# Start-up of the fused FFN, norm and rotate kernel: order of the first loads, PE warm-up, and division of the first weight splits between Pool and Vector

A Trainium2 kernel in raw Bass, reviewed for correctness before it was run.

## The reference

~~~python
import numpy as np
import jax
import jax.numpy as jnp
def _softmax(x, axis=-1):
    return jax.nn.softmax(x, axis=axis)
def _gelu(x):
    return jax.nn.gelu(x, approximate=True)
def _silu(x):
    return jax.nn.silu(x)
def _sigmoid(x):
    return jax.nn.sigmoid(x)
def _layernorm(x, axis=-1, eps=1e-05):
    m = jnp.mean(x, axis=axis, keepdims=True)
    v = jnp.var(x, axis=axis, keepdims=True)
    return (x - m) / jnp.sqrt(v + eps)
def _scatter_add(tgt, idx, src, axis=0):
    return tgt.at[idx].add(src)
def _segment_sum(src, seg, n):
    return jax.ops.segment_sum(src, seg, n)
kernel_name = 'mk_cond_seq_d2_seqx_r2_3e7d89'
def setup_inputs(seed: int=0):
    np.random.seed(seed)
    _w = jnp.asarray
    def _rec_inputs():
        import jax
        import jax.numpy as jnp
        _rk = jax.random.key(seed)
        x = -0.0002928 + 1 * jax.random.normal(jax.random.fold_in(_rk, 1), (2, 2048, 512), jnp.float32)
        _lenS = 2048 - jax.random.randint(jax.random.fold_in(_rk, 7), (2,), 0, max(1, 2048 // 4) + 1, jnp.int32)
        _lenS2 = 2048 - jax.random.randint(jax.random.fold_in(_rk, 8), (2,), 0, max(1, 2048 // 4) + 1, jnp.int32)
        itok_B_0_7 = jax.random.randint(jax.random.fold_in(_rk, 11), (2,), 0, 8, jnp.int32)
        condB_theta = jax.random.uniform(jax.random.fold_in(_rk, 12), (2,), jnp.float32, 0.0, 0.983423)
        condB_phi = jax.random.uniform(jax.random.fold_in(_rk, 13), (2,), jnp.float32, 0.0, 0.961312)
        return (x, itok_B_0_7, condB_theta, condB_phi)
    x, itok_B_0_7, condB_theta, condB_phi = _rec_inputs()
    def _L0_cond_setup():
        import jax, jax.numpy as jnp
        import numpy as np
        E, H, I = (8, 512, 2048)
        B, S = (4, 512)
        LN_EPS = 1e-12
        key = jax.random.key(seed)
        ks = jax.random.split(key, 8)
        x = jax.random.normal(ks[0], (B, S, H), dtype=jnp.float32)
        expert_idx = jax.random.randint(ks[1], (B,), 0, E, dtype=jnp.int64)
        Wi = jax.random.normal(ks[2], (E, H, I), dtype=jnp.float32) * 0.02
        bi = jnp.zeros((E, I), dtype=jnp.float32)
        Wo = jax.random.normal(ks[3], (E, I, H), dtype=jnp.float32) * 0.02
        bo = jnp.zeros((E, H), dtype=jnp.float32)
        gamma = jnp.ones((E, H), dtype=jnp.float32)
        beta = jnp.zeros((E, H), dtype=jnp.float32)
        return {'input_tensor': x, 'expert_idx': expert_idx, 'Wi': Wi, 'bi': bi, 'Wo': Wo, 'bo': bo, 'gamma': gamma, 'beta': beta}
    _L0_cond_all = _L0_cond_setup()
    _L0_cond_in = {k: v for k, v in _L0_cond_all.items() if k in ('Wi', 'bi', 'Wo', 'bo', 'gamma', 'beta')}
    del _L0_cond_all
    def _L1_cond_setup():
        import jax, jax.numpy as jnp
        import numpy as np
        key = jax.random.key(seed)
        k1, k2, k3 = jax.random.split(key, 3)
        B, N, D = (16, 2048, 512)
        embeddings = jax.random.normal(k1, (B, N, D), dtype=jnp.float32)
        theta = jax.random.uniform(k2, (B,), dtype=jnp.float32)
        phi = jax.random.uniform(k3, (B,), dtype=jnp.float32)
        return {'embeddings': embeddings, 'theta': theta, 'phi': phi}
    _L1_cond_all = _L1_cond_setup()
    _L1_cond_in = {k: v for k, v in _L1_cond_all.items() if k in ()}
    del _L1_cond_all
    return {'x': x, 'itok_B_0_7': itok_B_0_7, 'condB_theta': condB_theta, 'condB_phi': condB_phi, 'L0_cond_Wi': _L0_cond_in['Wi'], 'L0_cond_bi': _L0_cond_in['bi'], 'L0_cond_Wo': _L0_cond_in['Wo'], 'L0_cond_bo': _L0_cond_in['bo'], 'L0_cond_gamma': _L0_cond_in['gamma'], 'L0_cond_beta': _L0_cond_in['beta']}
def reference(x, itok_B_0_7, condB_theta, condB_phi, L0_cond_Wi, L0_cond_bi, L0_cond_Wo, L0_cond_bo, L0_cond_gamma, L0_cond_beta):
    import jax
    import jax.numpy as jnp
    def _L0_cond_ref(input_tensor, expert_idx, Wi, bi, Wo, bo, gamma, beta):
        import jax, jax.numpy as jnp
        import numpy as np
        E, H, I = (8, 512, 2048)
        B, S = (4, 512)
        LN_EPS = 1e-12
        Wi_b = Wi[expert_idx]
        bi_b = bi[expert_idx]
        Wo_b = Wo[expert_idx]
        bo_b = bo[expert_idx]
        g_b = gamma[expert_idx]
        be_b = beta[expert_idx]
        h = jax.nn.gelu(jnp.einsum('bsh,bhi->bsi', input_tensor, Wi_b) + bi_b[:, None, :], approximate=False)
        o = jnp.einsum('bsi,bih->bsh', h, Wo_b) + bo_b[:, None, :]
        r = o + input_tensor
        mu = jnp.mean(r, axis=-1, keepdims=True)
        var = jnp.mean(jnp.square(r - mu), axis=-1, keepdims=True)
        y = (r - mu) * jax.lax.rsqrt(var + LN_EPS)
        return y * g_b[:, None, :] + be_b[:, None, :]
    def _L1_cond_ref(embeddings, theta, phi):
        import jax, jax.numpy as jnp
        import numpy as np
        B, N, D = embeddings.shape
        e = embeddings.reshape(B, N, D // 4, 4)
        ct = jnp.cos(theta)[:, None, None]
        st = jnp.sin(theta)[:, None, None]
        cp = jnp.cos(phi)[:, None, None]
        sp = jnp.sin(phi)[:, None, None]
        x0, x1, x2, x3 = (e[..., 0], e[..., 1], e[..., 2], e[..., 3])
        out = jnp.stack([x0 * ct + x1 * st, -x0 * st + x1 * ct, x2 * cp + x3 * sp, -x2 * sp + x3 * cp], axis=-1)
        return out.reshape(B, N, D)
    x = _L0_cond_ref(x, itok_B_0_7, L0_cond_Wi, L0_cond_bi, L0_cond_Wo, L0_cond_bo, L0_cond_gamma, L0_cond_beta)
    x = _L1_cond_ref(x, condB_theta, condB_phi)
    return x
_drawn_inputs = setup_inputs
def setup_inputs(seed=0):
    import zlib
    import numpy as np
    out = dict(_drawn_inputs(seed))
    spreads = {'L0_cond_bi': (0.0, 0.1),
     'L0_cond_bo': (0.0, 0.1),
     'L0_cond_gamma': (1.0, 0.2),
     'L0_cond_beta': (0.0, 0.1)}
    factors = {}
    for name, (base, spread) in spreads.items():
        noise = np.random.default_rng([zlib.crc32(name.encode()), seed]).standard_normal(out[name].shape)
        drawn = base * np.exp(spread * noise) if base else spread * noise
        out[name] = jnp.asarray(drawn.astype(out[name].dtype))
    for name, factor in factors.items():
        out[name] = (out[name] * factor).astype(out[name].dtype)
    return out
~~~

## The kernel before

This version passed the check below.

~~~python
from contextlib import ExitStack
import concourse.bass as bass
from concourse import mybir
P = 128
F32 = mybir.dt.float32
F32R = mybir.dt.float32r
I32 = mybir.dt.int32
ALU = mybir.AluOpType
ACT = mybir.ActivationFunctionType
LN_EPS = 1e-12
INV_TWO_PI = 0.15915494309189535
TWO_PI_PARTS = (6.28125, 0.0019350051879882812, 3.0199159819567e-07)
ROUND_TO_INT = 12582912.0
PI_BELOW = 3.1415925
RSQRT_GUESS = 0x5F3759DF
NEWTON_STEPS = 3
class Count:
    def __init__(self, base=0):
        self.base, self.n = base, 0
    def next(self):
        self.n += 1
        return self.base + self.n
def build_ffn_norm_rotate(nc, x, itok, theta, phi, Wi, bi, Wo, bo, gamma, beta, out):
    B, S, H = x.shape
    E, _, I = Wi.shape
    RB = 512
    NT = RB // P
    NK = H // P
    NC = I // P
    NB = B * S // RB
    BB = S // RB
    Q = 32
    NG = P // Q
    TRIPLE = 3
    FIRST_SPLITS = 3
    HALVES = (slice(0, H // 2), slice(H // 2, H))
    assert (B, BB, NK, NT, NC) == (2, 4, 4, 4, 16)
    x_rows = x.rearrange("b (g t p) h -> (b g) p t h", p=P, t=NT)
    out_rows = out.rearrange("b (g t p) h -> (b g) p t h", p=P, t=NT)
    x_squares = x.rearrange("b (g m i) (G f) -> (b g) G i m f", i=Q, m=RB // Q, G=NG)
    itok_row = itok.rearrange("(a n) -> a n", a=1)
    theta_row = theta.rearrange("(a n) -> a n", a=1)
    phi_row = phi.rearrange("(a n) -> a n", a=1)
    with ExitStack() as ctx:
        def sb(name, shape, dt=F32):
            return ctx.enter_context(nc.sbuf_tensor(name, shape, dt))
        def sem(name):
            return ctx.enter_context(nc.semaphore(name))
        wi_hi = sb("wi_hi", [P, NK, I], F32R)
        wi_lo = sb("wi_lo", [P, NK, I], F32R)
        wo_hi = sb("wo_hi", [P, NC, H], F32R)
        wo_lo = sb("wo_lo", [P, NC, H], F32R)
        wi_raw = sb("wi_raw", [P, 2, NK, P])
        wo_raw = sb("wo_raw", [P, 2, H])
        rows = sb("rows", [P, 2, NT, H])
        x_sq = sb("x_sq", [P, RB // Q, P])
        xT_hi = sb("xT_hi", [P, NK, RB], F32R)
        xT_lo = sb("xT_lo", [P, NK, RB], F32R)
        hT_hi = sb("hT_hi", [P, 2, RB], F32R)
        hT_lo = sb("hT_lo", [P, 2, RB], F32R)
        bo_sb = sb("bo_sb", [P, B, H])
        gain_direct = sb("gain_direct", [P, B, H])
        gain_cross = sb("gain_cross", [P, B, H])
        shift = sb("shift", [P, B, H])
        shift_cross = sb("shift_cross", [P, H])
        cross_part = sb("cross_part", [P, H])
        identity = sb("identity", [P, P])
        bi_rows = sb("bi_rows", [B * NC, P])
        bi_cols = sb("bi_cols", [P, B * NC])
        angle = sb("angle", [P, 2 * B])
        turns = sb("turns", [P, 2 * B])
        turns_part = sb("turns_part", [P, 2 * B])
        sine = sb("sine", [P, 2 * B])
        minus_sine = sb("minus_sine", [P, 2 * B])
        half_sine = sb("half_sine", [P, 2 * B])
        cosine = sb("cosine", [P, 2 * B])
        stats = sb("stats", [P, NT + 1, 6])
        mean_var = sb("mean_var", [P, NT, 2])
        var = sb("var", [P, NT])
        minus_half_var = sb("minus_half_var", [P, NT])
        half_bits = sb("half_bits", [P, NT], I32)
        rstd = sb("rstd", [P, NT])
        newton = sb("newton", [P, NT])
        gelu_warm = sb("gelu_warm", [P, 1])
        acc = [ctx.enter_context(nc.psum_tensor(f"acc{t}", [P, H], F32)) for t in range(NT)]
        h_ps = [ctx.enter_context(nc.psum_tensor(f"h_ps{i}", [P, RB], F32)) for i in range(2)]
        tr_ps = [ctx.enter_context(nc.psum_tensor(f"tr_ps{i}", [P, RB], F32)) for i in range(2)]
        xT_banks = [tr_ps[k % 2] for k in range(NK)]
        xT_banks_of_first = [tr_ps[0], tr_ps[1], acc[2], acc[3]]
        half_banks = [tr_ps[0], acc[NT - 1]]
        wi_in = [sem(f"wi_in{i}") for i in range(2)]
        wo_in = [sem(f"wo_in{i}") for i in range(2)]
        rows_in = sem("rows_in")
        squares_in = sem("squares_in")
        bi_in, angle_in = sem("bi_in"), sem("angle_in")
        param_in = [sem(f"param_in{b}") for b in range(B)]
        stored = sem("stored")
        bi_transposed = sem("bi_transposed")
        s1_done = sem("s1_done")
        xT_used = sem("xT_used")
        s2_done = sem("s2_done")
        acc_done = sem("acc_done")
        xT_hi_ready = sem("xT_hi_ready")
        h_act_ready = sem("h_act_ready")
        w_hi_ready = sem("w_hi_ready")
        sine_ready = sem("sine_ready")
        transposed = sem("transposed")
        xT_lo_ready = sem("xT_lo_ready")
        h_lo_ready = sem("h_lo_ready")
        wi_ready = sem("wi_ready")
        wo_ready = sem("wo_ready")
        acc_free = sem("acc_free")
        norm_step = sem("norm_step")
        out_ready = sem("out_ready")
        bi_ready = sem("bi_ready")
        identity_cleared = sem("identity_cleared")
        identity_ready = sem("identity_ready")
        prep_step = sem("prep_step")
        params_ready = sem("params_ready")
        angle_ready = sem("angle_ready")
        rows_bo_ready = sem("rows_bo_ready")
        block = ctx.enter_context(nc.Block())
        def tiles_of(ap):
            return ap.rearrange("p (t r) -> p t r", t=NT)
        def pairs(ap):
            return ap.rearrange("p (q two) -> p q two", two=2)
        def swapped(ap):
            return pairs(ap)[:, :, ::-1]
        def load_wi(eng, expert, q):
            if q >= 2:
                eng.wait_ge(wi_ready, q - 1)
            cols = slice(q % NC * P, (q % NC + 1) * P)
            for G in range(NG):
                eng.dma_start(wi_raw[G * Q:(G + 1) * Q, q % 2], Wi[bass.ds(expert, 1), G * P:(G + 1) * P, cols]
                              .rearrange("e (k j) n -> j (e k) n", j=Q)).then_inc(wi_in[q % 2], 16)
        @block.sync
        def _(sp):
            def load_wo(q):
                if q >= 2:
                    sp.wait_ge(wo_ready, q - 1)
                sp.dma_start(wo_raw[:, q % 2], Wo[bass.ds(experts[q // NC], 1), q % NC * P:(q % NC + 1) * P, :]
                             .rearrange("e p n -> (e p) n")).then_inc(wo_in[q % 2], 16)
            def load_squares(g):
                if g > 0:
                    sp.wait_ge(transposed, NK * g)
                for G in range(NG):
                    sp.dma_start(x_sq[G * Q:(G + 1) * Q], x_squares[g, G]).then_inc(squares_in, 16)
            def load_rows(g):
                if g > 0:
                    sp.wait_ge(rows_in, 16 * g)
                sp.dma_start(rows[:, g % 2], x_rows[g]).then_inc(rows_in, 16)
            def store(g):
                sp.wait_ge(out_ready, NT * (g + 1))
                sp.dma_start(out_rows[g], rows[:, g % 2]).then_inc(stored, 16)
            def reload(g):
                sp.wait_ge(stored, 16 * (g + 1))
                load_rows(g + 2)
            load_squares(0)
            experts = [sp.value_load(itok_row[0:1, b:b + 1], min_val=0, max_val=E - 1) for b in range(B)]
            for b in range(B):
                sp.dma_start(bi_rows[b * NC:(b + 1) * NC, :], bi[bass.ds(experts[b], 1), :]
                             .rearrange("e (c p) -> (e c) p", p=P)).then_inc(bi_in, 16)
            load_wi(sp, experts[0], 1)
            load_wo(0)
            load_wo(1)
            for q in range(2, NC + 2):
                load_wi(sp, experts[q // NC], q)
                load_wo(q)
                if q == 3:
                    sp.dma_start(angle[:, 0:B], theta_row.to_broadcast([P, B])).then_inc(angle_in, 16)
                    sp.dma_start(angle[:, B:2 * B], phi_row.to_broadcast([P, B])).then_inc(angle_in, 16)
                    load_rows(0)
                if q == 5:
                    load_squares(1)
                if q in (6, 8):
                    b = q // 2 - 3
                    for src, dst in ((bo, bo_sb), (gamma, gain_direct), (beta, shift)):
                        sp.dma_start(dst[:, b], src[bass.ds(experts[b], 1), :].to_broadcast([P, H]))\
                          .then_inc(param_in[b], 16)
            load_rows(1)
            def run_block(g):
                load_squares(g + 1)
                store(g - 1)
                reload(g - 1)
            for g in range(1, BB - 1):
                run_block(g)
            load_squares(BB)
            for c in range(1, NC):
                if c + 1 < NC:
                    load_wi(sp, experts[1], NC + c + 1)
                if c >= 3:
                    load_wo(NC + c - 1)
                if c == 8:
                    store(BB - 2)
                if c == 10:
                    reload(BB - 2)
            load_wo(2 * NC - 1)
            for g in range(BB, NB - 1):
                run_block(g)
            store(NB - 2)
            last_pieces = [(t, slice(0, H)) for t in range(NT - 1)] + [(NT - 1, cols) for cols in HALVES]
            for i, (t, cols) in enumerate(last_pieces):
                sp.wait_ge(out_ready, NT * (NB - 1) + i + 1)
                sp.dma_start(out_rows[NB - 1, :, t, cols], rows[:, (NB - 1) % 2, t, cols]).then_inc(stored, 16)
            sp.wait_ge(stored, 16 * (NB - 1 + len(last_pieces)))
        @block.tensor
        def _(pe):
            def s1(g, seq, c, first=False):
                pe.wait_ge(wi_ready, NC * seq + c + 1)
                if not (first and c < 2):
                    pe.wait_ge(h_lo_ready, NC * g + c - 1)
                for k in range(NK):
                    if c == 0:
                        pe.wait_ge(xT_lo_ready, NK * g + k + 1)
                    cols = slice(c * P, (c + 1) * P)
                    for n, (w, v) in enumerate(((wi_hi, xT_hi), (wi_hi, xT_lo), (wi_lo, xT_hi))):
                        last = nc.tensor.matmul(h_ps[c % 2][:, :], w[:, k, cols], v[:, k, :],
                                                start=(k == 0 and n == 0), stop=(k == NK - 1 and n == TRIPLE - 1))
                    if c == NC - 1 and k < NK - 1:
                        last.then_inc(xT_used, 1)
                last.then_inc(s1_done, 1)
            def s2(g, seq, c, first=False):
                pe.wait_ge(wo_ready, NC * seq + c + 1)
                pe.wait_ge(h_lo_ready, NC * g + c + 1)
                for t in range(NT):
                    if c == 0 and not first:
                        pe.wait_ge(acc_free, NT * (g - 1) + t + 1)
                    tile = slice(t * P, (t + 1) * P)
                    for n, (v, w) in enumerate(((hT_hi, wo_hi), (hT_hi, wo_lo), (hT_lo, wo_hi))):
                        last = nc.tensor.matmul(acc[t][:, :], v[:, c % 2, tile], w[:, c, :],
                                                start=(c == 0 and n == 0), stop=(c == NC - 1 and n == TRIPLE - 1))
                    if c == NC - 1:
                        last.then_inc(acc_done, 1)
                if c < NC - 1:
                    last.then_inc(s2_done, 1)
            def s2_tile_of_last_block(t, bank, out_cols):
                pe.wait_ge(acc_free, NT * (NB - 2) + t + 1)
                for c in range(NC):
                    if t == 0:
                        pe.wait_ge(h_lo_ready, NC * (NB - 1) + c + 1)
                    cols = slice(c * P, (c + 1) * P)
                    for n, (v, w) in enumerate(((wi_hi, wo_hi), (wi_hi, wo_lo), (wi_lo, wo_hi))):
                        last = nc.tensor.matmul(bank[:, out_cols], v[:, t, cols], w[:, c, out_cols],
                                                start=(c == 0 and n == 0), stop=(c == NC - 1 and n == TRIPLE - 1))
                last.then_inc(acc_done, 1)
            def run_block(g, seq, next_seq, first=False):
                for c in range(NC - 1):
                    s1(g, seq, c + 1, first)
                    s2(g, seq, c, first)
                s1(g + 1, next_seq, 0)
                s2(g, seq, NC - 1, first)
            def first_s1():
                pe.wait_ge(w_hi_ready, 1)
                for n, (w, v) in enumerate(((wi_hi, xT_hi), (wi_lo, xT_hi), (wi_hi, xT_lo))):
                    if n == 1:
                        pe.wait_ge(wi_ready, 1)
                    for k in range(NK):
                        if n == 0:
                            pe.wait_ge(xT_hi_ready, k + 1)
                        elif n == 2:
                            pe.wait_ge(xT_lo_ready, k + 1)
                        last = nc.tensor.matmul(h_ps[0][:, :], w[:, k, 0:P], v[:, k, :], start=(n == 0 and k == 0),
                                                stop=(n == TRIPLE - 1 and k == NK - 1))
                last.then_inc(s1_done, 1)
            pe.wait_ge(identity_ready, 1)
            pe.wait_ge(bi_in, 32)
            nc.tensor.transpose(acc[0][:, 0:B * NC], bi_rows[:, :], identity[0:B * NC, 0:B * NC])\
              .then_inc(bi_transposed, 1)
            first_s1()
            run_block(0, 0, 0, first=True)
            with pe.Fori(1, NB - 1, 1) as g:
                run_block(g, g // BB, (g + 1) // BB)
            for c in range(1, NC):
                s1(NB - 1, B - 1, c)
            for t in range(NT - 1):
                s2_tile_of_last_block(t, acc[t], slice(0, H))
            for bank, out_cols in zip(half_banks, HALVES):
                s2_tile_of_last_block(NT - 1, bank, out_cols)
        @block.scalar
        def _(act):
            def split_wi(b, c):
                q = b * NC + c
                act.wait_ge(wi_in[q % 2], 16 * NG * (q // 2 + 1))
                if b:
                    act.wait_ge(s1_done, NC * (BB - 1) + c + 1)
                nc.scalar.copy(wi_hi[:, :, c * P:(c + 1) * P], wi_raw[:, q % 2]).then_inc(w_hi_ready, 1)
            def split_wo(b, c):
                q = b * NC + c
                act.wait_ge(wo_in[q % 2], 16 * (q // 2 + 1))
                if b:
                    wait_s2(BB - 1, c)
                nc.scalar.copy(wo_hi[:, c, :], wo_raw[:, q % 2]).then_inc(w_hi_ready, 1)
            def wait_s2(g, c):
                if c == NC - 1:
                    act.wait_ge(acc_done, NT * (g + 1))
                else:
                    act.wait_ge(s2_done, (NC - 1) * g + c + 1)
            def gelu(g, c, seq, first=False):
                act.wait_ge(s1_done, NC * g + c + 1)
                if c >= 2:
                    wait_s2(g, c - 2)
                elif not first:
                    wait_s2(g - 1, NC + c - 2)
                bias = bi_cols[:, NC * seq + c:NC * seq + c + 1]
                nc.scalar.activation(hT_hi[:, c % 2, :], h_ps[c % 2][:, :], ACT.Gelu, bias=bias)
                nc.scalar.activation(h_ps[c % 2][:, :], h_ps[c % 2][:, :], ACT.Gelu, bias=bias)\
                  .then_inc(h_act_ready, 1)
            def gelu_of_last_block(c):
                act.wait_ge(s1_done, NC * (NB - 1) + c + 1)
                bias = bi_cols[:, NC * (B - 1) + c:NC * (B - 1) + c + 1]
                nc.scalar.activation(wi_hi[:, :, c * P:(c + 1) * P], tiles_of(h_ps[c % 2][:, :]), ACT.Gelu, bias=bias)
                nc.scalar.activation(h_ps[c % 2][:, :], h_ps[c % 2][:, :], ACT.Gelu, bias=bias)\
                  .then_inc(h_act_ready, 1)
            def xT_hi_parts(g, ks, banks=xT_banks, first=False):
                for k in ks:
                    act.wait_ge(transposed, NK * g + k + 1)
                    if k == NK - 1 and not first:
                        act.wait_ge(s1_done, NC * g)
                    elif not first:
                        act.wait_ge(xT_used, (NK - 1) * (g - 1) + k + 1)
                    nc.scalar.copy(xT_hi[:, k, :], banks[k][:, :]).then_inc(xT_hi_ready, 1)
            def run_block(g, seq, first=False, split=None):
                for c in range(NC):
                    if c == NC - 1:
                        xT_hi_parts(g + 1, (0, 1, 2))
                    gelu(g, c, seq, first)
                    if split is not None:
                        split(c)
                xT_hi_parts(g + 1, (3,))
            def split_own(c):
                if c == NC // 2:
                    act.wait_ge(angle_ready, 1)
                    nc.scalar.activation(sine[:, :], angle[:, :], ACT.Sin)
                    nc.scalar.activation(half_sine[:, :], angle[:, :], ACT.Sin, scale=0.5).then_inc(sine_ready, 1)
                if c + 2 < NC:
                    split_wi(0, c + 2)
                if c + 1 < NC:
                    split_wo(0, c + 1)
            def split_next(c):
                split_wi(1, c)
                if c >= 2:
                    split_wo(1, c - 2)
            def split_rest(c):
                if c in (1, 2):
                    split_wo(1, NC - 3 + c)
            load_wi(act, act.value_load(itok_row[0:1, 0:1], min_val=0, max_val=E - 1), 0)
            act.wait_ge(identity_ready, 1)
            nc.scalar.activation(gelu_warm[:, :], identity[:, 0:1], ACT.Gelu)
            split_wi(0, 0)
            xT_hi_parts(0, range(NK), xT_banks_of_first, first=True)
            split_wi(0, 1)
            split_wo(0, 0)
            act.wait_ge(bi_ready, 1)
            run_block(0, 0, first=True, split=split_own)
            with act.Fori(1, BB - 1, 1) as g:
                run_block(g, 0)
            run_block(BB - 1, 0, split=split_next)
            run_block(BB, 1, split=split_rest)
            with act.Fori(BB + 1, NB - 1, 1) as g:
                run_block(g, 1)
            for c in range(NC):
                gelu_of_last_block(c)
        @block.vector
        def _(dve):
            splits = Count(FIRST_SPLITS)
            def split_wi(b, c):
                dve.wait_ge(w_hi_ready, splits.next())
                cols = slice(c * P, (c + 1) * P)
                nc.vector.tensor_tensor(wi_lo[:, :, cols], wi_raw[:, (b * NC + c) % 2],
                                        wi_hi[:, :, cols].bitcast(F32), ALU.subtract).then_inc(wi_ready, 1)
            def split_wo(b, c):
                dve.wait_ge(w_hi_ready, splits.next())
                nc.vector.tensor_tensor(wo_lo[:, c, :], wo_raw[:, (b * NC + c) % 2],
                                        wo_hi[:, c, :].bitcast(F32), ALU.subtract).then_inc(wo_ready, 1)
            def hT_lo_part(g, c):
                dve.wait_ge(h_act_ready, NC * g + c + 1)
                nc.vector.tensor_tensor(hT_lo[:, c % 2, :], h_ps[c % 2][:, :], hT_hi[:, c % 2, :].bitcast(F32),
                                        ALU.subtract).then_inc(h_lo_ready, 1)
            def hT_lo_part_of_last_block(c):
                dve.wait_ge(h_act_ready, NC * (NB - 1) + c + 1)
                cols = slice(c * P, (c + 1) * P)
                nc.vector.tensor_tensor(wi_lo[:, :, cols], tiles_of(h_ps[c % 2][:, :]), wi_hi[:, :, cols].bitcast(F32),
                                        ALU.subtract).then_inc(h_lo_ready, 1)
            def transpose_squares(g, k, banks=xT_banks, first=False):
                if not first:
                    dve.wait_ge(xT_lo_ready, NK * g + k - 1)
                if k == 0:
                    dve.wait_ge(squares_in, 16 * NG * (g + 1))
                nc.vector.transpose(banks[k][:, :].rearrange("p (m j) -> p m j", j=Q),
                                    x_sq[:, :, k * Q:(k + 1) * Q]).then_inc(transposed, 1)
            def xT_lo_parts(g, ks, banks=xT_banks):
                for k in ks:
                    dve.wait_ge(xT_hi_ready, NK * g + k + 1)
                    nc.vector.tensor_tensor(xT_lo[:, k, :], banks[k][:, :], xT_hi[:, k, :].bitcast(F32),
                                            ALU.subtract).then_inc(xT_lo_ready, 1)
            STEPS = NT + NT + 4 + 3 * NEWTON_STEPS + 3 * NT
            class Norm:
                def __init__(self, g, seq):
                    self.g, self.seq, self.slot = g, seq, g % 2
                    self.step = Count(STEPS * g)
                def tile(self, t):
                    return rows[:, bass.ds(self.slot, 1), t, :].rearrange("p a h -> p (a h)")
                def param(self, table):
                    return table[:, bass.ds(self.seq, 1), :].rearrange("p a h -> p (a h)")
                def link(self, instruction):
                    instruction.then_inc(norm_step, 1)
                    return self.step.next()
                def take_out(self, t):
                    if t == 0:
                        dve.wait_ge(rows_bo_ready, self.g + 1)
                    dve.wait_ge(acc_done, NT * self.g + t + 1)
                    r = self.tile(t)
                    nc.vector.tensor_tensor(r, acc[t][:, :], r, ALU.add).then_inc(acc_free, 1)
                def wait_rows(self, upto=NT):
                    dve.wait_ge(acc_free, NT * self.g + upto)
                def statistics(self, tiles):
                    for t in tiles:
                        self.done = self.link(nc.vector.bn_stats(stats[:, t, :], self.tile(t)))
                def wait_last_step(self):
                    dve.wait_ge(norm_step, self.done)
                def aggregate(self, tiles):
                    for t in tiles:
                        self.done = self.link(nc.vector.bn_aggr(mean_var[:, t, :], stats[:, t, :]))
                def guess(self, tiles):
                    cols = slice(tiles[0], tiles[-1] + 1)
                    self.wait_last_step()
                    self.link(nc.vector.tensor_scalar(minus_half_var[:, cols], mean_var[:, cols, 1], -0.5,
                                                      -0.5 * LN_EPS, ALU.mult, ALU.add))
                    self.done = self.link(nc.vector.tensor_scalar(var[:, cols], mean_var[:, cols, 1], LN_EPS, None,
                                                                  ALU.add))
                    self.wait_last_step()
                    self.done = self.link(nc.vector.tensor_scalar(half_bits[:, cols], var[:, cols].bitcast(I32), 1,
                                                                  None, ALU.logical_shift_right))
                    self.wait_last_step()
                    self.done = self.link(nc.vector.tensor_scalar(rstd[:, cols].bitcast(I32), half_bits[:, cols], -1.0,
                                                                  float(RSQRT_GUESS), ALU.mult, ALU.add))
                def newton_steps(self, tiles):
                    cols = slice(tiles[0], tiles[-1] + 1)
                    y, part = rstd[:, cols], newton[:, cols]
                    for _ in range(NEWTON_STEPS):
                        self.wait_last_step()
                        self.done = self.link(nc.vector.tensor_tensor(part, y, y, ALU.mult))
                        self.wait_last_step()
                        self.done = self.link(nc.vector.tensor_tensor(part, part, minus_half_var[:, cols], ALU.mult))
                        self.wait_last_step()
                        self.done = self.link(nc.vector.scalar_tensor_tensor(out=y, in0=part, scalar=1.5, in1=y,
                                                                             op0=ALU.add, op1=ALU.mult))
                def affine_and_turn(self, t):
                    self.gains(t)
                    self.turn_and_shift(t)
                def gains(self, t):
                    r, mean = self.tile(t), mean_var[:, t, 0:1]
                    if t == 0:
                        dve.wait_ge(params_ready, self.seq + 1)
                    self.wait_last_step()
                    self.link(nc.vector.scalar_tensor_tensor(
                        out=cross_part[:, :], in0=r, scalar=mean, in1=self.param(gain_cross),
                        op0=ALU.subtract, op1=ALU.mult))
                    self.done = self.link(nc.vector.scalar_tensor_tensor(
                        out=r, in0=r, scalar=mean, in1=self.param(gain_direct), op0=ALU.subtract, op1=ALU.mult))
                def turn_and_shift(self, t):
                    r = self.tile(t)
                    self.wait_last_step()
                    self.done = self.link(nc.vector.tensor_tensor(pairs(r), pairs(r), swapped(cross_part[:, :]),
                                                                  ALU.add))
                    self.wait_last_step()
                    nc.vector.scalar_tensor_tensor(
                        out=r, in0=r, scalar=rstd[:, t:t + 1], in1=self.param(shift),
                        op0=ALU.mult, op1=ALU.add).then_inc(out_ready, 1)
            ALL = range(NT)
            def norm_waits(norm, c):
                if c == 1:
                    norm.wait_rows()
                elif c == 2:
                    norm.wait_last_step()
            def norm_slot(norm, c):
                if c == 0:
                    for t in ALL:
                        norm.take_out(t)
                elif c == 1:
                    norm.statistics(ALL)
                elif c == 2:
                    norm.aggregate(ALL)
                    norm.guess(ALL)
                    norm.newton_steps(ALL)
                elif c - 3 < NT:
                    norm.affine_and_turn(c - 3)
            def run_last_block():
                norm = Norm(NB - 2, B - 1)
                for c in range(NC):
                    hT_lo_part_of_last_block(c)
                    if c in (0, 1):
                        norm.take_out(2 * c)
                        norm.take_out(2 * c + 1)
                    elif c in (2, 3):
                        norm.wait_rows(2 * (c - 2) + 2)
                        norm.statistics((2 * (c - 2), 2 * (c - 2) + 1))
                    elif c == 4:
                        norm.wait_last_step()
                        norm.aggregate(ALL)
                        norm.guess(ALL)
                    elif c == 5:
                        norm.newton_steps(ALL)
                    elif c % 2 == 0 and c < 6 + 2 * NT:
                        norm.gains(c // 2 - 3)
                    elif c < 6 + 2 * NT:
                        norm.turn_and_shift((c - 1) // 2 - 3)
            def norm_last_tile(norm, t):
                norm.take_out(t)
                norm.wait_rows(t + 1)
                norm.statistics((t,))
                norm.wait_last_step()
                norm.aggregate((t,))
                norm.guess((t,))
                norm.newton_steps((t,))
                norm.affine_and_turn(t)
            def norm_very_last_tile(norm):
                t, seq = NT - 1, B - 1
                r, mean, rs = norm.tile(t), mean_var[:, t, 0:1], rstd[:, t:t + 1]
                v, half_v = var[:, t:t + 1], minus_half_var[:, t:t + 1]
                for i, (bank, cols) in enumerate(zip(half_banks, HALVES)):
                    dve.wait_ge(acc_done, NT * NB + i)
                    nc.vector.tensor_tensor(r[:, cols], bank[:, cols], r[:, cols], ALU.add).then_inc(acc_free, 1)
                    dve.wait_ge(acc_free, NT * NB + i)
                    done = norm.link(nc.vector.bn_stats(stats[:, t + i, :], r[:, cols]))
                dve.wait_ge(norm_step, done)
                done = norm.link(nc.vector.bn_aggr(mean_var[:, t, :], stats[:, t:t + 2, :]))
                dve.wait_ge(norm_step, done)
                norm.link(nc.vector.tensor_scalar(half_v, mean_var[:, t, 1:2], -0.5, -0.5 * LN_EPS, ALU.mult, ALU.add))
                chain = norm.link(nc.vector.tensor_scalar(v, mean_var[:, t, 1:2], LN_EPS, None, ALU.add))
                norm.link(nc.vector.scalar_tensor_tensor(
                    out=cross_part[:, :], in0=r, scalar=mean, in1=gain_cross[:, seq], op0=ALU.subtract, op1=ALU.mult))
                dve.wait_ge(norm_step, chain)
                chain = norm.link(nc.vector.tensor_scalar(half_bits[:, t:t + 1], v.bitcast(I32), 1, None,
                                                          ALU.logical_shift_right))
                parts = norm.link(nc.vector.scalar_tensor_tensor(
                    out=r, in0=r, scalar=mean, in1=gain_direct[:, seq], op0=ALU.subtract, op1=ALU.mult))
                dve.wait_ge(norm_step, chain)
                chain = norm.link(nc.vector.tensor_scalar(rs.bitcast(I32), half_bits[:, t:t + 1], -1.0,
                                                          float(RSQRT_GUESS), ALU.mult, ALU.add))
                dve.wait_ge(norm_step, parts)
                norm.done = norm.link(nc.vector.tensor_tensor(pairs(r), pairs(r), swapped(cross_part[:, :]), ALU.add))
                norm.newton_steps((t,))
                norm.wait_last_step()
                for cols in HALVES:
                    nc.vector.scalar_tensor_tensor(out=r[:, cols], in0=r[:, cols], scalar=rs,
                                                   in1=shift[:, seq, cols], op0=ALU.mult, op1=ALU.add)\
                      .then_inc(out_ready, 1)
            def run_block(g, last_seq=None, split=None):
                norm = Norm(g - 1, last_seq) if last_seq is not None else None
                for c in range(NC):
                    if c == NC - 1:
                        xT_lo_parts(g + 1, (0,))
                        transpose_squares(g + 1, 2)
                        xT_lo_parts(g + 1, (1,))
                        transpose_squares(g + 1, 3)
                        xT_lo_parts(g + 1, (2,))
                    if norm is not None:
                        norm_waits(norm, c)
                    hT_lo_part(g, c)
                    if split is not None:
                        split(c)
                    if norm is not None:
                        norm_slot(norm, c)
                    if c == NC - 3:
                        transpose_squares(g + 1, 0)
                        transpose_squares(g + 1, 1)
                xT_lo_parts(g + 1, (3,))
            def split_own(c):
                if c + 2 < NC:
                    split_wi(0, c + 2)
                if c + 1 < NC:
                    split_wo(0, c + 1)
            def split_next(c):
                split_wi(1, c)
                if c >= 2:
                    split_wo(1, c - 2)
            def split_rest(c):
                if c in (1, 2):
                    split_wo(1, NC - 3 + c)
            for k in range(NK):
                transpose_squares(0, k, xT_banks_of_first, first=True)
            xT_lo_parts(0, range(NK), xT_banks_of_first)
            dve.wait_ge(bi_transposed, 1)
            nc.vector.tensor_copy(bi_cols[:, :], acc[0][:, 0:B * NC]).then_inc(bi_ready, 1)
            dve.wait_ge(wi_ready, 2)
            dve.wait_ge(wo_ready, 1)
            run_block(0, split=split_own)
            with dve.Fori(1, BB - 1, 1) as g:
                run_block(g, last_seq=0)
            run_block(BB - 1, last_seq=0, split=split_next)
            run_block(BB, last_seq=0, split=split_rest)
            with dve.Fori(BB + 1, NB - 1, 1) as g:
                run_block(g, last_seq=1)
            run_last_block()
            last_norm = Norm(NB - 1, B - 1)
            for t in range(NT - 1):
                norm_last_tile(last_norm, t)
            norm_very_last_tile(last_norm)
        @block.gpsimd
        def _(pool):
            nc.gpsimd.memset(identity[:, :], 0.0).then_inc(identity_cleared, 1)
            pool.wait_ge(identity_cleared, 1)
            nc.gpsimd.affine_select(out=identity[:, :], in_=identity[:, :], compare_op=ALU.not_equal, fill=1.0,
                                    base=0, pattern=[[-1, P]], channel_multiplier=1).then_inc(identity_ready, 1)
            def first_lo_part(n, lo, raw, hi, ready):
                pool.wait_ge(w_hi_ready, n + 1)
                nc.gpsimd.tensor_tensor(lo, raw, hi.bitcast(F32), ALU.subtract).then_inc(ready, 1)
            first_lo_part(0, wi_lo[:, :, 0:P], wi_raw[:, 0], wi_hi[:, :, 0:P], wi_ready)
            first_lo_part(1, wi_lo[:, :, P:2 * P], wi_raw[:, 1], wi_hi[:, :, P:2 * P], wi_ready)
            first_lo_part(2, wo_lo[:, 0, :], wo_raw[:, 0], wo_hi[:, 0, :], wo_ready)
            step = Count()
            def link(instruction):
                instruction.then_inc(prep_step, 1)
                pool.wait_ge(prep_step, step.next())
            pool.wait_ge(angle_in, 32)
            link(nc.gpsimd.tensor_scalar(turns[:, :], angle[:, :], INV_TWO_PI, ROUND_TO_INT, ALU.mult, ALU.add))
            link(nc.gpsimd.tensor_scalar(turns[:, :], turns[:, :], ROUND_TO_INT, None, ALU.subtract))
            for part in TWO_PI_PARTS:
                link(nc.gpsimd.tensor_scalar(turns_part[:, :], turns[:, :], part, None, ALU.mult))
                link(nc.gpsimd.tensor_tensor(angle[:, :], angle[:, :], turns_part[:, :], ALU.subtract))
            nc.gpsimd.tensor_scalar(angle[:, :], angle[:, :], PI_BELOW, -PI_BELOW, ALU.min, ALU.max)\
              .then_inc(angle_ready, 1)
            pool.wait_ge(sine_ready, 1)
            link(nc.gpsimd.tensor_tensor(cosine[:, :], half_sine[:, :], half_sine[:, :], ALU.mult))
            link(nc.gpsimd.tensor_scalar(cosine[:, :], cosine[:, :], -2.0, 1.0, ALU.mult, ALU.add))
            link(nc.gpsimd.tensor_scalar(minus_sine[:, :], sine[:, :], -1.0, None, ALU.mult))
            def turned(out_ap, in_ap, b, cross):
                o = out_ap.rearrange("p (q f two) -> p q f two", f=2, two=2)
                i = in_ap.rearrange("p (q f two) -> p q f two", f=2, two=2)
                for f in range(2):
                    col = slice(f * B + b, f * B + b + 1)
                    if not cross:
                        link(nc.gpsimd.tensor_scalar(o[:, :, f, :], i[:, :, f, :], cosine[:, col], None, ALU.mult))
                        continue
                    for e, table in ((0, minus_sine), (1, sine)):
                        link(nc.gpsimd.tensor_scalar(o[:, :, f, e], i[:, :, f, e], table[:, col], None, ALU.mult))
            for b in range(B):
                pool.wait_ge(param_in[b], 48)
                turned(gain_cross[:, b], gain_direct[:, b], b, cross=True)
                turned(gain_direct[:, b], gain_direct[:, b], b, cross=False)
                turned(shift_cross[:, :], shift[:, b], b, cross=True)
                turned(shift[:, b], shift[:, b], b, cross=False)
                nc.gpsimd.tensor_tensor(pairs(shift[:, b]), pairs(shift[:, b]), swapped(shift_cross[:, :]), ALU.add)\
                  .then_inc(params_ready, 1)
                pool.wait_ge(params_ready, b + 1)
            with pool.Fori(0, NB, 1) as g:
                pool.wait_ge(rows_in, 16 * (g + 1))
                r = rows[:, bass.ds(g % 2, 1), :, :].rearrange("p a t h -> p (a t) h")
                nc.gpsimd.tensor_tensor(r, r, bo_sb[:, bass.ds(g // BB, 1), :].to_broadcast([P, NT, H]), ALU.add)\
                  .then_inc(rows_bo_ready, 1)
_INS = ["x", "itok_B_0_7", "condB_theta", "condB_phi", "L0_cond_Wi", "L0_cond_bi", "L0_cond_Wo", "L0_cond_bo",
        "L0_cond_gamma", "L0_cond_beta"]
def kernel(**inputs):
    import numpy as _np
    import concourse.bacc as _bacc
    from concourse import mybir as _mybir
    from concourse.bass_utils import run_bass_kernel_spmd as _run
    nc = _bacc.Bacc("TRN2", target_bir_lowering=False, num_devices=1)
    arrays, args = {}, []
    for name in _INS:
        a = _np.ascontiguousarray(inputs[name])
        arrays[f"in_{name}_dram"] = a
        args.append(nc.dram_tensor(f"in_{name}_dram", a.shape, _mybir.dt.from_np(a.dtype), kind="ExternalInput").ap())
    x = arrays["in_x_dram"]
    out = nc.dram_tensor("out_0_dram", x.shape, _mybir.dt.float32, kind="ExternalOutput").ap()
    build_ffn_norm_rotate(nc, *args, out)
    r = _run(nc, [arrays], core_ids=[0])
    return r.results[0]["out_0_dram"]
~~~

## The change

The change shortens the time before the first dense matmuls. SP issues the second Wi chunk as soon as the first expert index is known, before the bias rows. The tensor engine runs fourteen throw-away matmuls on the identity into an idle PSUM bank, so that its clock gate opens while the loads are in flight. The low part of Wi chunk 1 moves from Pool to the faster Vector engine, and Pool keeps Wi chunk 0 and Wo chunk 0.

~~~diff
--- before.py
+++ after.py
@@ -31,9 +31,9 @@
     BB = S // RB
     Q = 32
     NG = P // Q
     TRIPLE = 3
-    FIRST_SPLITS = 3
+    WARM_UPS = 14
     HALVES = (slice(0, H // 2), slice(H // 2, H))
     assert (B, BB, NK, NT, NC) == (2, 4, 4, 4, 16)
     x_rows = x.rearrange("b (g t p) h -> (b g) p t h", p=P, t=NT)
     out_rows = out.rearrange("b (g t p) h -> (b g) p t h", p=P, t=NT)
@@ -155,13 +155,15 @@
             def reload(g):
                 sp.wait_ge(stored, 16 * (g + 1))
                 load_rows(g + 2)
             load_squares(0)
-            experts = [sp.value_load(itok_row[0:1, b:b + 1], min_val=0, max_val=E - 1) for b in range(B)]
+            experts = []
             for b in range(B):
+                experts.append(sp.value_load(itok_row[0:1, b:b + 1], min_val=0, max_val=E - 1))
+                if b == 0:
+                    load_wi(sp, experts[0], 1)
                 sp.dma_start(bi_rows[b * NC:(b + 1) * NC, :], bi[bass.ds(experts[b], 1), :]
                              .rearrange("e (c p) -> (e c) p", p=P)).then_inc(bi_in, 16)
-            load_wi(sp, experts[0], 1)
             load_wo(0)
             load_wo(1)
             for q in range(2, NC + 2):
                 load_wi(sp, experts[q // NC], q)
@@ -262,8 +264,10 @@
                         last = nc.tensor.matmul(h_ps[0][:, :], w[:, k, 0:P], v[:, k, :], start=(n == 0 and k == 0),
                                                 stop=(n == TRIPLE - 1 and k == NK - 1))
                 last.then_inc(s1_done, 1)
             pe.wait_ge(identity_ready, 1)
+            for _ in range(WARM_UPS):
+                nc.tensor.matmul(acc[1][:, 0:P], identity[:, :], identity[:, :], start=True, stop=True)
             pe.wait_ge(bi_in, 32)
             nc.tensor.transpose(acc[0][:, 0:B * NC], bi_rows[:, :], identity[0:B * NC, 0:B * NC])\
               .then_inc(bi_transposed, 1)
             first_s1()
@@ -361,9 +365,9 @@
             for c in range(NC):
                 gelu_of_last_block(c)
         @block.vector
         def _(dve):
-            splits = Count(FIRST_SPLITS)
+            splits = Count(1)
             def split_wi(b, c):
                 dve.wait_ge(w_hi_ready, splits.next())
                 cols = slice(c * P, (c + 1) * P)
                 nc.vector.tensor_tensor(wi_lo[:, :, cols], wi_raw[:, (b * NC + c) % 2],
@@ -582,10 +586,12 @@
                 transpose_squares(0, k, xT_banks_of_first, first=True)
             xT_lo_parts(0, range(NK), xT_banks_of_first)
             dve.wait_ge(bi_transposed, 1)
             nc.vector.tensor_copy(bi_cols[:, :], acc[0][:, 0:B * NC]).then_inc(bi_ready, 1)
-            dve.wait_ge(wi_ready, 2)
+            dve.wait_ge(wi_ready, 1)
+            split_wi(0, 1)
             dve.wait_ge(wo_ready, 1)
+            splits.next()
             run_block(0, split=split_own)
             with dve.Fori(1, BB - 1, 1) as g:
                 run_block(g, last_seq=0)
             run_block(BB - 1, last_seq=0, split=split_next)
@@ -606,9 +612,8 @@
             def first_lo_part(n, lo, raw, hi, ready):
                 pool.wait_ge(w_hi_ready, n + 1)
                 nc.gpsimd.tensor_tensor(lo, raw, hi.bitcast(F32), ALU.subtract).then_inc(ready, 1)
             first_lo_part(0, wi_lo[:, :, 0:P], wi_raw[:, 0], wi_hi[:, :, 0:P], wi_ready)
-            first_lo_part(1, wi_lo[:, :, P:2 * P], wi_raw[:, 1], wi_hi[:, :, P:2 * P], wi_ready)
             first_lo_part(2, wo_lo[:, 0, :], wo_raw[:, 0], wo_hi[:, 0, :], wo_ready)
             step = Count()
             def link(instruction):
                 instruction.then_inc(prep_step, 1)
~~~

## The check

The check is the build for the chip, then a run in the instruction-level simulator with its race detector on. The run must end, and the outputs must be finite and agree with the reference within bounds. The ways it can end:

A. it passes
B. a data race: two accesses to the same memory (SBUF, PSUM or DRAM) that nothing orders, a PSUM bank conflict among them
C. a semaphore race: a wait that different increments can meet, or an increment or clear that is not ordered with a wait and can change what the wait sees
D. deadlock or hang: instructions wait on each other for ever, whether the build finds the cycle, the simulator stops, or the run times out
E. NaN or inf turns up in an output or on the way
F. wrong values: finite, but they differ from the reference by more than the check allows
G. a read of memory that was never written or still holds another tile's data, or an access out of bounds
H. the build refuses the kernel: no space, an operand or instruction that the hardware rules do not allow, or a check of the builder such as low-precision accumulation
I. the chip stops the program with an error

## The review, before the run

**Split counter (`w_hi_ready`), the first risk.** ACT increments it in the order `split_wi(0, 0)` = 1, `split_wi(0, 1)` = 2, `split_wo(0, 0)` = 3, then 4, 5 and so on inside `split_own`.
- Pool still waits for 1 (`first_lo_part(0`) and 3 (`first_lo_part(2`).
- On Vector, `splits = Count(1)` gives 2 to the new `split_wi(0, 1)`, which is the right value.
- The bare `splits.next()` uses up 3 for Pool's Wo part. The first call in `run_block(0, split=split_own)` then gets 4, as `Count(3)` gave before. All later waits, `split_next` and `split_rest` included, are unchanged.

**`wi_ready`, now raised by Pool once and then by Vector.** Pool's increment makes 1. Vector runs `dve.wait_ge(wi_ready, 1)` before `split_wi(0, 1)`, so its increment can only be the second.
- A wait for 1 (`first_s1`, SP's `load_wi` of q=2) is met by Pool alone.
- A wait for 2 (`s1` with c=1, `load_wi` of q=3) needs Vector's.
- Totals are the same as before: 2 at entry to `run_block(0)`.

**`wo_ready`.** Pool makes 1, and `dve.wait_ge(wo_ready, 1)` still stands before Vector's first `split_wo`. The order of increments is fixed.

**`wi_raw` slot 1 and `wi_lo[:, :, P:2P]`.** The DMA is waited for by ACT (`wi_in[1]` >= 64, four DMAs of 16). ACT's copy raises `w_hi_ready` to 2 and Vector subtracts after that. SP overwrites slot 1 with q=3 only at `wi_ready` >= 2, after both readers. PE reads `wi_lo` chunk 1 only after `wi_ready` >= 2. The shapes are those of every other `split_wi`, and all operands start at partition 0.

**Deadlock.** Vector's new step needs `bi_transposed` (PE: identity, warm-ups, `bi_in` 32), Pool's first part, and ACT's second split.
- ACT reaches that split after `xT_hi_parts`, which needs only Vector's earlier transposes, and before its own `bi_ready` wait.
- SP issues wi q=1, both bias DMAs, wo 0 and wo 1 before its first blocking wait in `load_wi` q=2.
- No cycle closes.

**SP order.** `experts[0]` is appended before `load_wi(sp, experts[0], 1)`, and q=1 has no wait. Both expert values stay live for later loads, as they did before. `bi_in` still collects two increments of 16 against the wait for 32.

**Warm-up matmuls, the place that deserves the least trust.** Fourteen fp32 matmuls write `acc[1][:, 0:P]` with `start=True, stop=True`.
- Their source `identity` is ordered by `identity_ready` and never written again.
- `acc[1]` is one of eight full banks. `xT_banks_of_first` uses `tr_ps[0]`, `tr_ps[1]`, `acc[2]` and `acc[3]`, and the bias transpose uses `acc[0]`. No other engine touches `acc[1]` until `take_out`, so no bank collision is possible.
- The fourteen writes overlap each other with no semaphore, but only PE writes them. The Trainium skill's PSUM page says matmuls start and complete in program order. The existing accumulation chains already rely on that.
- The real first use in `s2` has `start=(c == 0 and n == 0)` over all 512 columns. That clears the bank's written bits and overwrites, so no warm-up value survives.
- Shapes are K=M=N=128 with both operands fp32, and 128 columns fit one bank. fp32 operands on PE are already used by the transpose.

**Other reads and numerics.** The subtraction for chunk 1 is the same, on another engine. The later handling of `hT`, `xT`, norm and stores is untouched. `FIRST_SPLITS` has no remaining use. Nothing reads memory that was formerly filled by the removed Pool call without the new Vector write.

Chances: A 0.94, B 0.02, C 0.01, D 0.01, E 0.003, F 0.005, G 0.002, H 0.008, I 0.002.

Forecast: A.

## The result

The version passed the check.

## Which parts matter

Each of these was run through the same check:

- the change without its part at lines 266 to 266 (from `pe.wait_ge(bi_in, 32)`) of the kernel before: passed the check
- the change without its part at lines 586 to 588 (from `dve.wait_ge(wi_ready, 2)`) of the kernel before: deadlocked ("DeadlockException: Deadlock detected! / simulate(): machine quiescent with 45 timeline(s) still parked — deadlock: /   core 0 I-1053: parked on DeviceAcquire { device: Engine { engine: PE, component: WAIT_STAGE }, role: OTHER, parts: DeviceParts { mask: 65535, mode: 0 } }")

## Why

The version passes because the split counters still give every waiter the value it had before, although one producer moved from Pool to Vector.

**The Vector hand-over.** ACT raises `w_hi_ready` once per copy: `split_wi(0, 0)` makes 1, `split_wi(0, 1)` makes 2, `split_wo(0, 0)` makes 3. With `splits = Count(1)`, Vector's new `split_wi(0, 1)` waits for 2. The bare `splits.next()` spends 3, which belongs to Pool's Wo part. The first split inside `run_block(0, split=split_own)` waits for 4, as it did with `Count(FIRST_SPLITS)`. Had `splits.next()` been forgotten, every later Vector split would wait one copy too early and could read `wi_hi` or `wo_hi` before ACT wrote it. That slip was not run.

**The order of the first two `wi_ready` increments.** Pool raises it for chunk 0, then Vector for chunk 1. `dve.wait_ge(wi_ready, 1)` stands before Vector's `split_wi(0, 1)`, so Vector's increment can only be the second. Without that line, Vector could satisfy `pe.wait_ge(wi_ready, 1)` in `first_s1` while Pool's chunk 0 was unfinished. That slip was not run either.

**What the left-out run decides.** Without the part at lines 586 to 588, Pool's call for chunk 1 is still gone, but Vector again executes `dve.wait_ge(wi_ready, 2)`. Before that line in Vector's order there is no `wi_ready` increment; Vector's first one stands after it, in `split_wi(0, c + 2)` of `run_block(0, split=split_own)`. Pool supplies 1 and nothing more. So Vector waits for a value that only its own later code could supply.

The others stop behind it:
- PE's `s1` for c=1 in `run_block(0, ...)` stands after `first_s1` and waits for `wi_ready` 2.
- SP's `load_wi` of q=3 also waits for 2.
- Pool waits on `angle_in`, whose loads SP issues only after that `load_wi`.
- ACT passes its `bi_ready` wait and `split_own(0)`, then waits in `gelu(0, 1)` for `s1_done` 2.

The tool said "machine quiescent with 45 timeline(s) still parked". The one timeline printed is on PE; the message names no semaphore, so the chain above is read from the code. The run shows that, with Vector's old wait for 2 in place, Pool's call cannot be removed without adding Vector's step.

**The warm-up matmuls.** The run without the part at line 266 passed, so they are not needed for correct results, and the full version shows that they do no harm. The fourteen writes go to `acc[1][:, 0:P]`. The other banks used before `run_block(0, ...)` are `acc[0]` for the bias rows, `h_ps[0]` for the first `s1`, and `tr_ps[0]`, `tr_ps[1]`, `acc[2]`, `acc[3]` for the squares. Had they gone to `acc[2]` or `acc[3]`, PE would have written a bank that Vector's transposes fill and ACT reads, with nothing ordering the two (not run). The Trainium skill's PSUM page says matmuls complete in program order, and the first real use in `s2` carries `start=(c == 0 and n == 0)` over the full 512 columns, so no warm-up value survives.

**The SP order.** `experts[0]` exists before `load_wi(sp, experts[0], 1)`. The wi q=1 load, both bias loads and both early Wo loads precede SP's first wait on `wi_ready`.

**Not settled.** The move of `load_wi`, `Count(1)`, `splits.next()` and the removal of Pool's call were not run singly. No run shows whether the start-up became shorter.

## On a chip

The pass says nothing about whether fourteen matmuls open the PE clock gate in time. The Trainium skill's page "TensorE: Matmul & The Clock Gate" describes a free-running activity window of about 3.4 µs, so the point of warm-up can vary from run to run. Nothing shown times this kernel on a chip.

## The review in hindsight

The forecast was right. The deciding step was the count of `w_hi_ready` (1, 2, 3, then 4) against `Count(1)`, one `split_wi` and one bare `next()`, together with the remark that Vector's `wi_ready` increment can only be the second because of `dve.wait_ge(wi_ready, 1)`. The left-out run agrees with the review's account of who supplies `wi_ready` 2: take Vector's step away and no increment that can be reached does.

The deadlock paragraph traced SP's first blocking wait and ACT's order, which are places where a cycle could have closed.

One argument was weaker than stated. "fp32 operands on PE are already used by the transpose" does not by itself cover a plain matmul with both operands fp32, since the kernel's other plain matmuls use the F32R tiles. The pass settles that the build accepts it. The review was also right that `acc[1]` is idle at that time. The run without the warm-ups, which it trusted least, passed; the left-out run that failed was the one without Vector's step.

## What to carry to other kernels

When one engine takes over a producer step from another, count each semaphore again from zero, and check that the increments each wait needs can be reached without that wait having passed, whether directly or through another engine. Removing the old increment and adding the new one are one change: here, leaving the new step out deadlocked the machine. When two engines raise the same semaphore, look for the wait that fixes which increment comes first. For throw-away matmuls, check that their bank is idle at that time and that the first real matmul there starts a new accumulation group.
